# Re-timing of the LSTM cell, its output writes and residual loads, the late weight sums and the one-bank gate steps in the fused LSTM and fast-matmul kernel

A Trainium2 kernel in Tile, reviewed for correctness before it was run.

## The reference

~~~python
import numpy as np
import jax
import jax.numpy as jnp
def _softmax(x, axis=-1):
    return jax.nn.softmax(x, axis=axis)
def _gelu(x):
    return jax.nn.gelu(x, approximate=True)
def _silu(x):
    return jax.nn.silu(x)
def _sigmoid(x):
    return jax.nn.sigmoid(x)
def _layernorm(x, axis=-1, eps=1e-05):
    m = jnp.mean(x, axis=axis, keepdims=True)
    v = jnp.var(x, axis=axis, keepdims=True)
    return (x - m) / jnp.sqrt(v + eps)
def _scatter_add(tgt, idx, src, axis=0):
    return tgt.at[idx].add(src)
def _segment_sum(src, seg, n):
    return jax.ops.segment_sum(src, seg, n)
kernel_name = 'mk_cond_resid_d1_seqx_r2_26c2ff'
def setup_inputs(seed: int=0):
    np.random.seed(seed)
    _w = jnp.asarray
    def _rec_inputs():
        import jax
        import jax.numpy as jnp
        _rk = jax.random.key(seed)
        x = -0.000125 + 0.9999 * jax.random.normal(jax.random.fold_in(_rk, 1), (32, 512, 512), jnp.float32)
        _lenS = 512 - jax.random.randint(jax.random.fold_in(_rk, 7), (32,), 0, max(1, 512 // 4) + 1, jnp.int32)
        _lenS2 = 512 - jax.random.randint(jax.random.fold_in(_rk, 8), (32,), 0, max(1, 512 // 4) + 1, jnp.int32)
        cond_1024 = -0.00493535 + 1.00056 * jax.random.normal(jax.random.fold_in(_rk, 11), (32, 512), jnp.float32)
        return (x, cond_1024)
    x, cond_1024 = _rec_inputs()
    def _L0_cond_setup():
        import jax, jax.numpy as jnp
        import numpy as np
        import math
        N, T, D, H = (64, 256, 512, 512)
        def lstm_forward(x, h0, Wx, Wh, b):
            Hd = h0.shape[1]
            xW = jnp.einsum('ntd,dg->ntg', x, Wx) + b
            c0 = jnp.zeros_like(h0)
            def step(carry, xw_t):
                prev_h, prev_c = carry
                a = xw_t + prev_h @ Wh
                i = jax.nn.sigmoid(a[:, :Hd])
                f = jax.nn.sigmoid(a[:, Hd:2 * Hd])
                o = jax.nn.sigmoid(a[:, 2 * Hd:3 * Hd])
                g = jnp.tanh(a[:, 3 * Hd:])
                next_c = f * prev_c + i * g
                next_h = o * jnp.tanh(next_c)
                return ((next_h, next_c), next_h)
            (_, _), hs = jax.lax.scan(step, (h0, c0), jnp.swapaxes(xW, 0, 1))
            return jnp.swapaxes(hs, 0, 1)
        key = jax.random.key(seed)
        k1, k2, k3, k4 = jax.random.split(key, 4)
        x = jax.random.normal(k1, (N, T, D), dtype=jnp.float32)
        h0 = jax.random.normal(k2, (N, H), dtype=jnp.float32)
        Wx = jax.random.normal(k3, (D, 4 * H), dtype=jnp.float32) / math.sqrt(D)
        Wh = jax.random.normal(k4, (H, 4 * H), dtype=jnp.float32) / math.sqrt(H)
        b = jnp.zeros((4 * H,), dtype=jnp.float32)
        return {'x': x, 'h0': h0, 'Wx': Wx, 'Wh': Wh, 'b': b}
    _L0_cond_all = _L0_cond_setup()
    _L0_cond_in = {k: v for k, v in _L0_cond_all.items() if k in ('Wx', 'Wh', 'b')}
    del _L0_cond_all
    return {'x': x, 'cond_1024': cond_1024, 'L0_cond_Wx': _L0_cond_in['Wx'], 'L0_cond_Wh': _L0_cond_in['Wh'], 'L0_cond_b': _L0_cond_in['b']}
def reference(x, cond_1024, L0_cond_Wx, L0_cond_Wh, L0_cond_b):
    import jax
    import jax.numpy as jnp
    def _L0_cond_ref(x, h0, Wx, Wh, b):
        import jax, jax.numpy as jnp
        import numpy as np
        import math
        N, T, D, H = (64, 256, 512, 512)
        def lstm_forward(x, h0, Wx, Wh, b):
            Hd = h0.shape[1]
            xW = jnp.einsum('ntd,dg->ntg', x, Wx) + b
            c0 = jnp.zeros_like(h0)
            def step(carry, xw_t):
                prev_h, prev_c = carry
                a = xw_t + prev_h @ Wh
                i = jax.nn.sigmoid(a[:, :Hd])
                f = jax.nn.sigmoid(a[:, Hd:2 * Hd])
                o = jax.nn.sigmoid(a[:, 2 * Hd:3 * Hd])
                g = jnp.tanh(a[:, 3 * Hd:])
                next_c = f * prev_c + i * g
                next_h = o * jnp.tanh(next_c)
                return ((next_h, next_c), next_h)
            (_, _), hs = jax.lax.scan(step, (h0, c0), jnp.swapaxes(xW, 0, 1))
            return jnp.swapaxes(hs, 0, 1)
        return lstm_forward(x, h0, Wx, Wh, b)
    x = x + _L0_cond_ref(x, cond_1024, L0_cond_Wx, L0_cond_Wh, L0_cond_b)
    return x
_drawn_inputs = setup_inputs
def setup_inputs(seed=0):
    import zlib
    import numpy as np
    out = dict(_drawn_inputs(seed))
    spreads = {'L0_cond_b': (0.0, 0.1)}
    factors = {}
    for name, (base, spread) in spreads.items():
        noise = np.random.default_rng([zlib.crc32(name.encode()), seed]).standard_normal(out[name].shape)
        drawn = base * np.exp(spread * noise) if base else spread * noise
        out[name] = jnp.asarray(drawn.astype(out[name].dtype))
    for name, factor in factors.items():
        out[name] = (out[name] * factor).astype(out[name].dtype)
    return out
~~~

## The kernel before

This version passed the check below.

Parts that the change does not touch are left out, as marked.

~~~python
from bisect import insort
from contextlib import ExitStack
from itertools import count as count_from
import concourse.bass as bass
import concourse.tile as tile
from concourse import mybir
from concourse._compat import with_exitstack
F32 = mybir.dt.float32
AF = mybir.ActivationFunctionType
PSUM = bass.MemoryType.PSUM
DRAM = bass.MemoryType.DRAM
P = 128
B = 32
T = 512
NJ = 4
G = 4
IFG = 3 * P
ROW = 8
NROWS = T // ROW
C = 256
MO = 4
A_OPS = [('add', 2, 3), ('add', 1, 8), ('add', 0, 9), ('add', 6, 7), ('sub', 11, 0), ('sub', 6, 4), ('sub', 13, 2), ('sub', 12, 1), ('add', 1, 3), ('add', 13, 16), ('add', 5, 8), ('add', 3, 5), ('add', 4, 18), ('sub', 6, 0), ('sub', 4, 11), ('add', 5, 22), ('add', 19, 21), ('sub', 7, 19)]
A_OF = [0, 8, 0, 1, 9, 10, 11, 1, 12, 14, 15, 17, 16, 5, 13, 18, 2, 19, 20, 4, 21, 22, 23, 24, 25, 7]
B_OF = [[(2, 1), (3, 1)], [(6, 1)], [(3, 1), (0, -1)], [(4, 1), (6, 1)], [(0, 1), (6, 1)], [(0, 1)], [(1, 1), (3, 1)], [(4, 1), (7, -1)], [(1, 1), (3, 1), (4, 1), (6, 1), (5, -1), (7, -1)], [(3, 1), (0, -1)], [(4, 1), (6, 1), (5, -1), (7, -1)], [(0, 1), (7, -1)], [(4, 1), (0, -1)], [(5, 1)], [(3, 1), (7, -1)], [(1, 1), (6, 1), (2, -1)], [(2, 1), (6, -1)], [(1, 1), (6, 1), (2, -1), (5, -1)], [(2, 1), (1, -1)], [(1, 1)], [(0, 1), (2, 1), (5, 1), (7, 1), (1, -1), (3, -1), (4, -1), (6, -1)], [(1, 1), (3, 1), (7, -1)], [(7, 1)], [(1, 1), (4, 1), (6, 1), (2, -1), (5, -1), (7, -1)], [(4, 1), (7, -1)], [(5, 1), (7, 1), (1, -1), (3, -1)]]
C_OPS = [('sub', 4, 1), ('sub', 26, 3), ('sub', 26, 5), ('sub', 2, 28), ('sub', 3, 28), ('sub', 0, 29), ('sub', 29, 7), ('sub', 6, 32), ('add', 3, 32), ('sub', 33, 8), ('add', 8, 0), ('sub', 9, 27), ('add', 35, 10), ('sub', 11, 7), ('add', 37, 39), ('add', 27, 12), ('add', 39, 12), ('sub', 14, 40), ('sub', 13, 15), ('sub', 1, 15), ('sub', 16, 44), ('add', 1, 16), ('sub', 46, 17), ('sub', 45, 18), ('add', 13, 19), ('sub', 19, 49), ('sub', 20, 2), ('sub', 52, 42), ('sub', 21, 19), ('add', 6, 54), ('add', 14, 55), ('add', 14, 54), ('add', 53, 22), ('add', 55, 22), ('sub', 23, 17), ('add', 56, 60), ('add', 58, 61), ('add', 24, 61), ('add', 52, 63), ('sub', 63, 36), ('sub', 25, 57), ('sub', 25, 65)]
C_OF = [30, 38, 31, 34, 41, 48, 47, 43, 62, 50, 51, 59, 64, 66, 67, 56]
R = len(A_OF)
PAIR_A_OPS = [('add', 0, 1), ('add', 2, 3), ('add', 0, 3), ('sub', 1, 3), ('sub', 2, 0), ('sub', 5, 0), ('sub', 1, 9)]
PAIR_A_OF = [4, 5, 0, 3, 0, 6, 1, 10, 7, 8, 8, 9, 3, 5]
PAIR_B = [22, 5, 19, 12, 14, 11, 13, 1, 24, 2, 16, 26, 17, 18]
PAIR_C_OPS = [('add', 2, 6), ('add', 0, 4), ('add', 1, 4), ('add', 1, 3), ('add', 0, 3), ('add', 18, 5), ('sub', 16, 5), ('add', 19, 8), ('add', 20, 9), ('add', 2, 11), ('add', 23, 10), ('sub', 24, 12), ('add', 23, 13), ('add', 24, 13), ('add', 26, 7)]
PAIR_C_OF = [21, 14, 28, 15, 17, 25, 27, 22]
B_OF.append([(1, 1), (6, 1), (2, -1)])
PER = ROW * MO
HEAD = 6 * ROW
TAIL = 2 * ROW
NSB = (T - HEAD - TAIL) // PER
END = HEAD + NSB * PER
assert END + TAIL == T
LEAD = 25
NODES = 10
FIXED = 160
ROOM = 4300
FIRST_SUMS = 1200
BETWEEN = 1300
HEAD_ROOM = 5000
FEWER = 400
FILL_ROOM = 3000
HALF_ROOM = 1800
SPACING = 5
LATE_ORDER = (1, 0, 2, 3, (0, (0, 1)), (0, (2, 3)))
COPIED = (23, 24, 25)
SLACK = [2, 2, 2, 8]
PAIR_SLACK = [2, 6]
AHEAD = 5
RAW_FIRST = 4
# ... lines 57 to 67 left out
ROWS_AT = rows_by_use()
PAIR_ROW = 2
UNITS = (
# ... lines 71 to 75 left out
EARLY = 2
RESIDENT = (0, 1, 5)
B_AT = [B_OF.index(b) for b in B_OF]
B_OPS = [
# ... lines 80 to 120 left out
def check_sums():
    value = {b: {b: 1} for b in range(8)}
    for op in B_OPS:
        if isinstance(op, int):
            continue
        n, how, a, b = op
        total = dict(value[a])
        for block, sign in value[b].items():
            total[block] = total.get(block, 0) + (sign if how == "add" else -sign)
        value[8 + n] = {block: sign for block, sign in total.items() if sign}
    for n, terms in enumerate(B_OF):
        assert len(terms) == 1 or value[8 + B_AT[n]] == dict(terms)
check_sums()
PAIR_AT = len(UNITS)
PAIRS = len(PAIR_A_OF)
SECOND_AT = PAIR_AT + PAIRS
OFF = 16
START_STEP = HEAD - LEAD
START = START_STEP + OFF
UNIT_AT = list(range(len(UNITS)))
def second_begin(n):
    return n + n * (START - SECOND_AT - PAIRS) // PAIRS
def begin(n):
    half, at = divmod(n, R // 2)
    return PER // 2 * half + at + (at >= 5) + (at >= 9)
def streamed(n):
    return len(B_OF[n]) > 1 or B_OF[n][0][0] not in RESIDENT
LAST = START + PER * (NSB - 1) + begin(R - 1)
HALVES = LAST + 3 - OFF
LOAD_AT = (2, 14, 15)
EARLY_SUMS = (
# ... lines 152 to 156 left out
    (14, 7, 8.5, None, "sub", 3, 7),
    (18, 7, 9, 2, "sub", 2, 1),
    (17, 8, 9.5, 3, "sub", 9, 5),
    (11, 8, 10, None, "sub", 0, 7),
)
LATE_SUMS = (
    (0, 16, 17, "add", 2, 3, True),
    (4, 19, 19.9, "add", 0, 6, True),
    (3, 21, 22.5, "add", 4, 6, True),
    (10, 24, 25, "sub", 8, 5, False),
    (10, 25, 26, "sub", 8, 7, True),
    (8, 28, 29.5, "add", 8, 1, False),
    (8, 29, 31, "add", 8, 3, True),
    (23, 34, 35, "sub", 8, 3, False),
    (23, 34, 36, "sub", 8, 2, True),
    (20, 38, 39, "sub", 0, 8, False),
    (20, 38, 40, "sub", 8, 3, True),
    (6, 41, 42, "add", 1, 3, True),
    (21, 44, 45, "sub", 8, 7, True),
    (25, 47, 48, "sub", 5, 8, True),
)
SINGLES = ((23, 22, 7), (24, 1, 6))
RELEASES = ((26, 4), (27, 6), (41, 2), (43, 3), (46, 7))
SINGLES = ((23, 22, 7), (24, 1, 6))
ROWS_IN = (0, 1, 2, 11)
ROWS_FIRST = (0, 2, 4, 11)
DIRECT = (14, 12, 11)
EARLY_SINGLES = (1, 22)
XW_AT = 13
LATE_ROW = END // ROW
LATE_END = END + ROW + 4
LATE_AT = [LAST + 2 + SPACING * u for u in range(NJ + 2)]
LATE_PLAN = (
# ... lines 190 to 192 left out
    ((2, 0), (2, 1), (3, 0)),
    ((3, 1), (4, 0), (4, 1)),
)
FILL_FROM, FILL_TO = LAST + 4, T - 4 + OFF
AT_LAST = 3
WHOLE_FROM = 6
class Scheme:
    def __init__(self, mo, a_ops, a_of, b_of, c_ops, c_of, begin, late5, copied, slack):
        self.mo, self.a_ops, self.a_of, self.b_of, self.c_ops, self.c_of = mo, a_ops, a_of, b_of, c_ops, c_of
        self.begin, self.late5 = begin, late5
        r = self.r = len(a_of)
        self.node_uses = [a_of.count(v) for v in range(2 * mo + len(a_ops))]
        for _, a, b in a_ops:
# ... lines 206 to 208 left out
        for _, a, b in c_ops:
            ready.append(max(ready[a], ready[b]))
        self.by_ready = {n: [r + i for i in range(len(c_ops)) if ready[r + i] == n] for n in range(r)}
        uses = self.uses = [0] * len(ready)
# ... lines 213 to 233 left out
        for v in range(len(ready) - 1, r - 1, -1):
            n = ready[v]
            limit[v] = min(
                [limit[u] if u not in at_half else done_at(ready[u]) for u in users[v]]
                + [done_at(n) + 1 + slack[at // NJ] for at, u in enumerate(c_of) if u == v]
            )
            if v not in at_half and limit[v] < done_at(n) + 2:
                at_half.add(v)
class Run:
    def __init__(self, scheme, at, row):
        self.scheme, self.at, self.row = scheme, at, row
CYCLE = Scheme(
    MO, A_OPS, A_OF, list(range(R)), C_OPS, C_OF, begin, lambda n: n % (R // 2) in (4, 8, 12), COPIED, SLACK
)
FIRST_PAIR, SECOND_PAIR = (
    Scheme(2, PAIR_A_OPS, PAIR_A_OF, PAIR_B, PAIR_C_OPS, PAIR_C_OF, begin, lambda n: False, (), slack)
    for begin, slack in ((lambda n: n, [2, 2]), (second_begin, PAIR_SLACK))
)
RUNS = [Run(FIRST_PAIR, PAIR_AT, PAIR_ROW), Run(SECOND_PAIR, SECOND_AT, PAIR_ROW + 2)] + [
    Run(CYCLE, START + PER * sb, HEAD // ROW + MO * sb) for sb in range(NSB)
]
AT_FIRST = ((4, (4,)), (3, (2, 3)), (2, (7,)), (0, (1,)), (1, (6,)), (0, (5,)))
IN_STEPS = ((4, (4,)), (2, (7,)), (0, (1,)), (1, (6,)), (0, (5,)), (1, (5,)), (3, (2, 3)))
# ... lines 257 to 268 left out
):
    nc = tc.nc
    const = ctx.enter_context(tc.tile_pool(name="const", bufs=1))
    xpool = ctx.enter_context(tc.tile_pool(name="xpool", bufs=7))
    spool = ctx.enter_context(tc.tile_pool(name="spool", bufs=4))
    rpool = ctx.enter_context(tc.tile_pool(name="rpool", bufs=1))
    upool = ctx.enter_context(tc.tile_pool(name="upool", bufs=1))
    opool = ctx.enter_context(tc.tile_pool(name="opool", bufs=2))
    work = ctx.enter_context(tc.tile_pool(name="work", bufs=1))
    dram = ctx.enter_context(tc.tile_pool(name="dram", bufs=1, space=DRAM))
    psum = ctx.enter_context(tc.tile_pool(name="psum", bufs=1, space=PSUM))
    gates = [psum.tile([P, G * P], F32, name=f"gates_{i}") for i in range(2)]
    accs = [psum.tile([P, 2, C], F32, name=f"acc_{i}") for i in range(2)]
    p5 = psum.tile([P, 2, C], F32, name="p5")
    pps = [psum.tile([P, 2, C], F32, name=f"pp_{i}") for i in range(3)]
    bias_t = const.tile([P, G * NJ], F32, name="bias_t")
    bias_sb = const.tile([P, G * P], F32, name="bias_sb")
    h_init = const.tile([P, NJ, B], F32, name="h_init")
    wh_sb = const.tile([P, NJ, NJ, 2 * C], F32, name="wh_sb")
    raw_sb = const.tile([P, 8, 4, C], F32, name="raw_sb")
    raw = [raw_sb[:, i] for i in range(8)]
    tt_sb = const.tile([P, 8, 4, C], F32, name="tt_sb")
    tt_ = [tt_sb[:, i] for i in range(8)]
    rows, xw, stored = {}, {}, {}
    def load_row(i, a=0, b=ROW, queue=nc.sync):
        if i not in rows:
            rows[i] = xpool.tile([P, ROW, NJ, B], F32, name=f"row_{i}", tag="row")
# ... lines 296 to 300 left out
    def load_residual(t):
        m = xr[t] = xr[t + 1] = opool.tile([P, 2, NJ, B], F32, name=f"xr_{t}", tag="xr")
# ... lines 303 to 309 left out
    c_init = work.tile([P, P], F32, name="c_init", tag="c", bufs=2)
# ... lines 311 to 341 left out
    PLACE = {1: (0, 0), 5: (0, 1), 6: (0, 2), 4: (1, 0), 7: (1, 1), 2: (1, 2), 3: (1, 3)}
    kept = {
        n: (
            dram.tile([P, 3 * C], F32, name=f"keep_a_{n}"),
            dram.tile([P, 4 * C], F32, name=f"keep_b_{n}"),
# ... lines 347 to 350 left out
    def keep(n, parts):
# ... lines 352 to 356 left out
        a, b = (t.rearrange("p (n c) -> p n c", c=C) for t in kept[n])
        for to, part in zip((a[:, 0:1], a[:, 1:3], b[:, 0:2], b[:, 2:4]), parts):
            nc.sync.dma_start(out=to, in_=part)
    def parts_of(i):
        return raw[i][:, 0:1], tt_[i][:, 0:2], tt_[i][:, 2:4], raw[i][:, 2:4]
    def ring(n, name):
        return (
            rpool.tile([P, 3, C], F32, name=f"wa_{name}", tag="wa", bufs=3),
            rpool.tile([P, 4, C], F32, name=f"wb_{name}", tag="wb", bufs=4),
# ... lines 366 to 369 left out
    def sources(u):
        return parts_of(u) if isinstance(u, int) else u if len(u) == 4 else views(u)
    def combine(engine, to, how, a, b, parts):
        for part in parts:
            fn = engine.tensor_add if how == "add" else engine.tensor_sub
            fn(sources(to)[part], sources(a)[part], sources(b)[part])
    state = {}
    A_PART, B_PART, WHOLE = (0, 1), (2, 3), (0, 1, 2, 3)
    scratch = []
    def scratch_tile(i):
        return xpool.tile([P, ROW, NJ, B], F32, name=f"scratch_{i}", tag="row").rearrange("p t q b -> p (t q b)")
# ... lines 381 to 385 left out
        stored_sums.update((n, half) for half in range(2))
    storing = []
    def store_sums():
        while storing:
            dst, src = storing.pop(0)
            nc.gpsimd.dma_start(out=dst, in_=src)
    def make(n, at, by, to, how, a, b, keeps=True):
        done = []
        ahead = sums_made[:]
        sums_made.append(done)
        def part(k):
            t = to()
            combine(nc.vector, t, how, a() if callable(a) else a, b() if callable(b) else b, (k,))
            done.append(k)
            if keeps and len(t) == 4:
                dst = kept[n][k // 2].rearrange("p (n c) -> p n c", c=C)
                cut = slice(*((0, 1), (1, 3), (0, 2), (2, 4))[k])
                nc.sync.dma_start(out=dst[:, cut], in_=t[k])
            elif keeps and k % 2:
                dst, src = kept[n][k // 2], t[k // 2].rearrange("p n c -> p (n c)")
                if at < OFF:
                    nc.sync.dma_start(out=dst, in_=src)
                else:
                    storing.append((dst, src))
            if keeps and k % 2:
                stored_sums.add((n, k // 2))
        for k in range(4):
            push(
                by + k / 8,
                (1 if k == 0 else 2) * C,
                lambda k=k: part(k),
                lambda _, k=k: state["window"] >= at and len(done) == k and all(len(d) == 4 for d in ahead),
            )
    def in_ring(n):
        job = jobs[PAIR_AT + PAIR_B.index(n)]
        def to():
            if not hasattr(job, "ring"):
                job.ring = ring(None, f"make_{n}")
            return job.ring
        return to
    S = [lambda i=i: scratch[i] for i in range(5)]
    def head(v):
        state["window"] = v
        if v == 2:
            tiles = []
            for i in range(2):
                k = PAIR_ROW + 1 + i
                rows[k] = xpool.tile([P, ROW, NJ, B], F32, name=f"row_{k}", tag="row")
                tiles.append(scratch_tile(i))
            unit_free.append(rows[PAIR_ROW + 2].rearrange("p (h t) q b -> p h (t q b)", h=2))
            scratch.extend(ring(None, name) for name in ("early_0", "early_1"))
            in_ring(12)()
            extra.append(tiles[0].rearrange("p (h c) -> p h c", h=2))
            scratch.append(scratch_set(tiles[1], tiles[0]))
            spread = [upool.tile([P, 2, C], F32, name=f"early_{i}", tag="xw", bufs=4) for i in range(4)]
            scratch.append((spread[0][:, 0:1], *spread[1:]))
            late.append(tiles[1])
            for args in EARLY_SUMS:
                n, at, by, to, how, a, b = args
                make(n, at, by, S[to] if isinstance(to, int) else in_ring(n), how, *(u if u < 8 else S[u - 8] for u in (a, b)))
        if v == PAIR_AT + 4:
            pair_free.extend(
                spool.tile([P, 2, 2 * C], F32, name=f"slot_h{i}", tag="sums", bufs=2) for i in range(2)
            )
        if v == PAIR_AT + 5:
            pair_free.extend(t for t in unit_free if any(t is u for u in spare + pair_slots))
            pair_free.insert(len(pair_free) - 1, extra[0])
        if v == OFF:
            scratch.append(scratch_set(late[0], scratch_tile(2)))
            for n, at, by, how, a, b, keeps in LATE_SUMS:
                make(n, at, by, S[4], how, *(u if u < 8 else S[4] for u in (a, b)), keeps)
        for at, n, i in SINGLES:
            if v == at:
                keep_now(n, i)
        for at, i in RELEASES:
            if v == at:
                free.extend(as_slot(t[i]) for t in (raw, tt_))
        if v == SECOND_AT + 6:
            assert len(pair_free) == 6
            pair_free[:] = [t for t in pair_free if t is not extra[0]]
            for t in pair_free:
                if any(t is u for u in pair_slots):
                    node_free.extend(pair[:, e] for pair, u in zip(node_pairs[3:], pair_slots) if u is t for e in range(2))
                else:
                    free.append(t)
            pair_free.clear()
    def inner_sums(a, s):
# ... lines 473 to 483 left out
    due, order = [], count_from(0)
    def push(window, columns, fn, ready):
        insort(due, (window, next(order), columns, fn, ready))
    def run_due(v, room):
        i = spent = 0
        while i < len(due):
            window, _, columns, fn, ready = due[i]
            if window > v and (columns + FIXED > room - spent or not ready(v)):
                i += 1
                continue
            assert ready(window)
            due.pop(i)
            fn()
            spent += columns + FIXED
            i = 0
        return spent
    nodes, node_uses = {}, {}
    node_pairs = [const.tile([P, 2, ROW, 2, B], F32, name=f"nodes_{i}") for i in range(NODES // 2)]
# ... lines 502 to 506 left out
    def node_done(sb, v):
# ... lines 508 to 510 left out
        if node_uses[sb, v] == 0:
            node_free.append(nodes.pop((sb, v)))
    def push_sums(job, sb, n):
        mo, a_ops, a_of = sb.scheme.mo, sb.scheme.a_ops, sb.scheme.a_of
        def want(v):
# ... lines 516 to 520 left out
            node_uses[sb, v] = sb.scheme.node_uses[v]
            def make():
                dst = nodes[sb, v] = node_free.pop(0)
                fn = nc.vector.tensor_add if how == "add" else nc.vector.tensor_sub
# ... lines 525 to 535 left out
        def push_sum(i, fn):
            def go():
                s[i] = spool.tile([P, 4, B], F32, name=f"s{i}_{sb.at}_{n}", tag=f"s{i}", bufs=(4, 6, 4, 4)[i])
# ... lines 539 to 556 left out
    count = 0
    def new_job(w, late5=False):
        nonlocal count
        job = Job()
# ... lines 561 to 590 left out
    def products(v):
# ... lines 592 to 600 left out
        for late, parts in enumerate(LATE_PLAN):
            job = jobs.get(v - late)
            for s, part in parts if job and job.w >= LATE_AT[0] else ():
                product(job, s, part)
                given[0] += 1
    def evacuate(v, room):
        taken = run_due(v - 0.5, FIRST_SUMS if room else 0)
        taken += finish_halves(v)
# ... lines 609 to 648 left out
    def copy_first(job):
        job.pu = upool.tile([P, 2, C], F32, name=f"pu_{job.w}", tag="pu", bufs=4)
        nc.scalar.copy(job.pu[:, 0], job.acc)
    def copy_fifth(job):
        job.p5 = upool.tile([P, C], F32, name=f"p5_{job.w}", tag="p5", bufs=4)
        nc.scalar.copy(job.p5, p5[:, job.w if job.w < EARLY else 0])
    spare = [const.tile([P, 2, 2 * C], F32, name="slot")]
# ... lines 656 to 663 left out
    def store(i, j, f):
        if i not in stored:
            stored[i] = dram.tile([ROW, P, 2 * C], F32, name=f"xw_{i}", tag="xw", bufs=8)
# ... lines 667 to 669 left out
    def store_half(i, h, js, f):
        if i not in stored:
            stored[i] = dram.tile([ROW, P, 2 * C], F32, name=f"xw_{i}", tag="xw", bufs=8)
# ... lines 673 to 777 left out
    def flat(bank):
        return bank if len(bank.shape) == 2 else bank.rearrange("p n c -> p (n c)")
    def direct(t, bank, qs=range(4), cols=slice(0, 2 * C)):
        i, a = divmod(t, ROW)
        for q in qs:
            k, e = divmod(q, 2)
            for j in range(NJ):
# ... lines 785 to 791 left out
                )
    def keep_direct(t, bank, room):
        xw[t] = room
        nc.vector.tensor_add(xw[t], flat(bank), bias_sb)
# ... lines 796 to 800 left out
    def tail_room():
        if not node_free:
            f = free.pop(0)
            node_free.extend(f[:, e].rearrange("p (t e b) -> p t e b", t=ROW, e=2) for e in range(2))
        return node_free.pop(0).rearrange("p t e b -> p (t e b)")
    def tail_products(v):
        if v <= FILL_FROM:
# ... lines 808 to 812 left out
        goal = given[1] + (total - 2 * AT_LAST - given[1]) * (v - FILL_FROM) // (FILL_TO - FILL_FROM)
        goal = min(goal, total - 2 * AT_LAST + AT_LAST * max(0, v - FILL_TO))
        while pieces and given[0] < goal:
            t, q, cols = pieces.pop(0)
            if t == T - 1:
                direct_half(q, cols)
# ... lines 819 to 822 left out
            if q == NJ - 1 and cols.stop == 2 * C:
                whole.append(t)
    def fill_bias(t):
        xw[t] = upool.tile([P, G * P], F32, name=f"xw_{t}", tag="xw", bufs=4)
        nc.scalar.copy(xw[t], bias_sb)
    def load_xw(t):
        i, a = divmod(t, ROW)
        nc.gpsimd.dma_start(out=xw[t], in_=stored[i][a], accum_op=mybir.AluOpType.add)
    halves = gates[HALVES % 2], gates[(HALVES + 1) % 2]
    HP = P // 2
    def half(a, m):
# ... lines 834 to 837 left out
    def direct_half(q, m):
# ... lines 839 to 842 left out
        for j in range(NJ):
            nc.tensor.matmul(
                bank_half(m, T - 1)[j * B : (j + 1) * B],
                rows[i][:, a, q],
                half(raw[NJ * k + j][:, 2 * e : 2 * e + 2].rearrange("p n c -> p (n c)"), m),
                start=False,
                stop=True,
                skip_group_check=True,
            )
    def seed_half(t, m):
        if t < T - 1:
            nc.scalar.copy(bank_half(m), half(xw[t], m))
    def filling(v):
        found = 0
        for late, ss in IN_STEPS:
            job = jobs.get(v - late)
            if job and job.w < LATE_AT[0]:
                found += sum((1 if job.w >= PAIR_AT else 2) for s in ss if s != 5 or job.w5 == v)
        return found
    def in_one(t):
        return 0 < t < HALVES and filling(t + OFF) >= WHOLE_FROM
    def out_bank(t):
        return gates[t % 2 if in_one(t) else (t + 1) % 2]
    def seed_first(t):
        if t == HALVES:
            seed_half(t, 0)
        elif t < HALVES:
            end = G * P if in_one(t) and in_one(t - 1) else IFG
            nc.scalar.copy(gates[t % 2][:, 0:end], xw[t][:, 0:end])
    def seed_last(t):
        if t == HALVES:
            seed_half(t, 1)
        elif t < HALVES and not (in_one(t) and in_one(t - 1)):
            nc.scalar.copy(out_bank(t)[:, IFG:], xw[t][:, IFG:])
    def seed_next(k):
        seeds = [lambda: seed_first(k + 2), lambda: seed_last(k + 1)]
        for seed in reversed(seeds) if in_one(k + 1) else seeds:
            seed()
    state.update(c=c_init, ht=h_init)
    ig = work.tile([P, P], F32, name="ig")
    def h_part(t):
        parts = ((gates[t % 2], slice(0, IFG)), (gates[(t + 1) % 2], slice(IFG, G * P)))
        for g, cols in ((gates[t % 2], slice(0, G * P)),) if in_one(t) else parts:
            for k in range(NJ):
                for j in range(NJ):
                    nc.tensor.matmul(
                        g[j * B : (j + 1) * B, cols],
                        state["ht"][:, k, :],
                        wh_sb[:, k, j, cols],
                        start=False,
                        stop=True,
                        skip_group_check=True,
                    )
    def h_halves(t):
        for ks in ((0, 1), (2, 3)):
            for m in range(2):
                for k in ks:
                    for j in range(NJ):
                        nc.tensor.matmul(
                            bank_half(m, t)[j * B : (j + 1) * B],
                            state["ht"][:, k, :],
                            half(wh_sb[:, k, j], m),
                            start=False,
                            stop=True,
                            skip_group_check=True,
                        )
    def x_last():
        state["x"] = work.tile([P, P], F32, name="x_last")
        nc.vector.transpose(state["x"], xr[T - 1][:, 1].rearrange("p q b -> p (q b)"))
    def cell(t):
        n, tt = divmod(t, ROW)
        s = work.tile([P, G, P], F32, name=f"s_{t}", tag="s")
        fc = work.tile([P, P], F32, name=f"fc_{t}", tag="fc")
        c = work.tile([P, P], F32, name=f"c_{t}", tag="c", bufs=2)
        tc_t, h = ig, fc
        ht = work.tile([P, NJ, B], F32, name=f"ht_{t}", tag="ht", bufs=3)
        g = gates[t % 2].rearrange("p (g u) -> p g u", u=P)
        o = out_bank(t).rearrange("p (g u) -> p g u", u=P)[:, 3]
        nc.scalar.activation(s[:, 0:2], g[:, 0:2], AF.Sigmoid)
        nc.scalar.activation(s[:, 2], g[:, 2], AF.Tanh)
        nc.scalar.activation(s[:, 3], o, AF.Sigmoid)
        nc.vector.tensor_mul(fc, s[:, 1], state["c"])
        nc.vector.tensor_mul(ig, s[:, 0], s[:, 2])
        nc.vector.tensor_add(c, fc, ig)
        pieces = [slice(a * B, b * B) for a, b in (((0, 1), (1, NJ)) if in_one(t) else ((0, NJ),))]
        for u in pieces:
            nc.scalar.activation(tc_t[:, u], c[:, u], AF.Tanh)
        for u in pieces:
            nc.vector.tensor_mul(h[:, u], s[:, 3, u], tc_t[:, u])
        for u in pieces:
            nc.vector.transpose(ht.rearrange("p q b -> p (q b)")[:, u], h[:, u])
        state["c"], state["ht"] = c, ht
        put_step(t)
    def cell_halves(t):
        n, tt = divmod(t, ROW)
        s = work.tile([P, G, P], F32, name=f"s_{t}", tag="s")
        fc = work.tile([P, P], F32, name=f"fc_{t}", tag="fc")
        c = work.tile([P, P], F32, name=f"c_{t}", tag="c", bufs=2)
        ht = work.tile([P, NJ, B], F32, name=f"ht_{t}", tag="ht", bufs=3) if t < T - 1 else None
        us = [slice(m * HP, (m + 1) * HP) for m in range(2)]
        def gates_of(m):
            g, u = bank_half(m, t), us[m]
            nc.scalar.activation(s[:, 0:2, u], g[:, 0:2], AF.Sigmoid)
            nc.scalar.activation(s[:, 2, u], g[:, 2], AF.Tanh)
            nc.scalar.activation(s[:, 3, u], g[:, 3], AF.Sigmoid)
        def sums_of(m):
            u = us[m]
            nc.vector.tensor_mul(fc[:, u], s[:, 1, u], state["c"][:, u])
            nc.vector.tensor_mul(ig[:, u], s[:, 0, u], s[:, 2, u])
            nc.vector.tensor_add(c[:, u], fc[:, u], ig[:, u])
        def end_of(m):
            u = us[m]
            if t == T - 1:
                nc.vector.tensor_mul(fc[:, u], s[:, 3, u], ig[:, u])
                nc.vector.tensor_add(ig[:, u], fc[:, u], state["x"][:, u])
                return
            ks = ((2 * m, 2 * m + 1), (2 * m + 1, 2 * m + 2)) if m == 0 else ((2 * m, 2 * m + 2),)
            for a, b in ks:
                nc.vector.tensor_mul(fc[:, a * B : b * B], s[:, 3, a * B : b * B], ig[:, a * B : b * B])
            for a, b in ks:
                nc.vector.transpose(ht[:, a:b].rearrange("p q b -> p (q b)"), fc[:, a * B : b * B])
        gates_of(0)
        seed_half(t + 1, 0)
        sums_of(0)
        nc.scalar.activation(ig[:, us[0]], c[:, us[0]], AF.Tanh)
        if t == T - 1:
            gates_of(1)
            sums_of(1)
            nc.scalar.activation(ig[:, us[1]], c[:, us[1]], AF.Tanh)
            end_of(0)
            end_of(1)
            nc.sync.dma_start(out=out[n][:, tt * P : (tt + 1) * P], in_=ig)
            return
        end_of(0)
        gates_of(1)
        seed_half(t + 1, 1)
        sums_of(1)
        nc.scalar.activation(ig[:, us[1]], c[:, us[1]], AF.Tanh)
        end_of(1)
        state["c"], state["ht"] = c, ht
        put_step(t)
    def put_step(t):
        n, tt = divmod(t, ROW)
        ht = state["ht"]
        if tt % 2 == 0:
            state["oc"] = opool.tile([P, 2, NJ, B], F32, name=f"oc_{t}", tag="oc")
        (nc.gpsimd if t < T - 3 else nc.vector).tensor_add(state["oc"][:, tt % 2], xr[t][:, tt % 2], ht)
        if tt % 2 == 1 or t == T - 2:
            m = tt % 2 + 1
            nc.sync.dma_start(
                out=out[n][:, (tt + 1 - m) * P : (tt + 1) * P],
                in_=state["oc"][:, 0:m].rearrange("p t q b -> p (t q b)"),
            )
    for u, (i, j) in zip(UNIT_AT, UNITS):
        job = new_job(u)
        job.kind = (i, j)
    for run in RUNS:
        for n in range(run.scheme.r):
            job = new_job(run.at + run.scheme.begin(n), run.scheme.late5(n))
            job.kind = (run, n)
    for w, j in zip(LATE_AT, LATE_ORDER):
        job = new_job(w, True)
        job.kind = (None, j)
        job.acc, job.pp = jobs[LATE_AT[0]].acc, jobs[LATE_AT[0]].pp
    head_sums = {}
    def prepare(v):
# ... lines 1009 to 1014 left out
        if i not in head_sums:
            both = spool.tile([P, 4, 4, 2, B], F32, name=f"s_h{i}", tag="sums", bufs=2)
# ... lines 1017 to 1024 left out
    def announce(v):
        while later and later[0] <= v + AHEAD:
            job = jobs[later.pop(0)]
            describe(job, *job.kind)
    def describe_half(job, h, js):
        row = LATE_ROW + 1
        if not late_half:
            def begin():
                f = free.pop(0).rearrange("p k (g t b) -> p k g t b", g=8, t=2)
                for k in range(2):
                    made, more = inner_sums(half_block(raw_block(row, k), h), f[:, k, 0:4])
                    late_half.append(made)
                    half_ops.extend(more)
                half_ops.pop(0)()
            for m in range(8):
                push(
                    job.w - 3 + m / 4,
                    P // 2,
                    lambda m=m: begin() if m == 0 else half_ops.pop(0)(),
                    lambda v, m=m: v >= job.w - 3 and (len(half_ops) == 8 - m or m == 0),
                )
# ... lines 1046 to 1048 left out
    def describe_late(job, j):
        def make(i):
            def begin():
                if not late_pairs:
                    assert len(node_free) == NODES
                    node_free.clear()
                    late_pairs.extend(node_pairs)
                tt_[i] = late_pairs.pop(0).rearrange("p m t e b -> p (m t e b)").rearrange("p (n c) -> p n c", c=C)
                ops.extend(t_sums(i))
                ops.pop(0)()
# ... lines 1059 to 1116 left out
    def fetch(v):
        job = jobs.get(v + 2)
        if job and LATE_AT[0] > job.w >= PAIR_AT and job.kept:
            assert {(job.factor, 0), (job.factor, 1)} <= stored_sums, (v, job.factor)
            job.ring = [rpool.tile([P, 3, C], F32, name=f"wa_{job.w}", tag="wa", bufs=3), None]
            nc.sync.dma_start(out=job.ring[0].rearrange("p n c -> p (n c)"), in_=job.kept[0])
        job = jobs.get(v)
        if job and LATE_AT[0] > job.w >= PAIR_AT and job.kept:
            job.ring[1] = rpool.tile([P, 4, C], F32, name=f"wb_{job.w}", tag="wb", bufs=4)
# ... lines 1126 to 1128 left out
        for i in [i for i in range(8) if i not in RESIDENT][2 * (v - LAST) - 2 : 2 * (v - LAST)] if v > LAST else ():
# ... lines 1130 to 1132 left out
            else:
                raw[i] = rpool.tile([P, 4, C], F32, name=f"raw_again_{i}", tag="wb", bufs=4)
# ... lines 1135 to 1141 left out
    with tc.manual_schedule():
        warm = work.tile([P, G, P], F32, name="warm", tag="s")
# ... lines 1144 to 1161 left out
        for op in parts[0]:
            op()
        made[0].pop(0)()
        parts[1].pop(0)()
        made[0].pop(0)()
        parts[1].pop(0)()
        product(first, 5)
        copy_fifth(first)
        product(first, 6)
        made[0].pop()()
        product(first, 3)
        product(second, 1)
        copy_first(second)
        product(second, 2)
        nc.vector.tensor_add(first.pu[:, 1], first.acc, first.p5)
        parts[1].pop()()
        made[0].pop()()
        for op in (*made[1][:2], made[1][3], made[1][2]):
            op()
# ... lines 1181 to 1184 left out
        more = [op for j in range(1, NJ) for op in t_pair(j)]
        more.pop(0)()
        nc.vector.tensor_add(second.pu[:, 1], second.acc, second.p5)
        for v in range(EARLY, OFF):
            head(v)
            if v == NJ + 2:
# ... lines 1191 to 1197 left out
            if XW_AT <= v < XW_AT + 3:
                load_xw(v - XW_AT)
            run_due(v + 1, 0)
            evacuate_at_first(v)
            for op in prepare(v):
                op()
            for op in more[: NJ + EARLY - v - (v == EARLY)]:
                more.pop(0)()
            run_due(v + 1, (FILL_ROOM if v >= 4 else FILL_ROOM // 2) if v < PAIR_AT else 0)
            products(v)
            fetch(v)
        seed_first(0)
        seed_last(0)
        seed_first(1)
        for k in range(T):
            if k % 2 == 0 and k + 2 < T:
                load_residual(k + 2)
            (h_part if k < HALVES else h_halves)(k)
            v = k + OFF
            if v < START + 14:
                head(v)
            announce(v)
            for op in prepare(v):
                op()
            room = HEAD_ROOM if v < START - 4 else ROOM if k < HALVES - 1 else HALF_ROOM
            lacks = 0
            if v < START + 8:
                lacks = sum(len(ss) for late, ss in IN_STEPS if v - late not in jobs and (late, ss) != (1, (5,)))
                room -= FEWER * lacks
            run_due(v, room - evacuate(v, room))
            products(v)
            tail_products(v)
            if k + 3 < LATE_END:
                load_xw(k + 3)
            store_sums()
            fetch(v)
            if k == T - 2:
                x_last()
            if k + 4 < LATE_END and lacks < 2:
                fill_bias(k + 4)
            (cell if k < HALVES else cell_halves)(k)
            if k + 4 < LATE_END and lacks >= 2:
                fill_bias(k + 4)
            seed_next(k)
        assert not due
_INS = ["x", "cond_1024", "L0_cond_Wx", "L0_cond_Wh", "L0_cond_b"]
def _laid_out(name, a):
# ... lines 1245 to 1259 left out
def kernel(**inputs):
# ... lines 1261 to 1264 left out
    from concourse.bass_utils import run_bass_kernel_spmd as _run
    nc = _bacc.Bacc("TRN2", target_bir_lowering=False, num_devices=1, dynamic_dma_scratch_size=1024)
    arrays, args = {}, []
    for name in _INS:
        a = _laid_out(name, _np.asarray(inputs[name]))
        arrays[f"in_{name}_dram"] = a
        args.append(nc.dram_tensor(f"in_{name}_dram", a.shape, _mybir.dt.from_np(a.dtype), kind="ExternalInput").ap())
    args.append(nc.dram_tensor("out_0_dram", (NROWS, P, ROW * P), F32, kind="ExternalOutput").ap())
# ... lines 1273 to 1282 left out
~~~

## The change

The change aims to shorten the recurrent critical path. All steps after step 0 with at least five filler products now keep their four gates in one PSUM bank, and the five-product steps run a cell split into a 32-column piece and a 96-column piece, so that the next step's first matmuls can start earlier. The residual add of steps 0 to 471 leaves GpSimd for the Vector engine; it is queued in `outgoing` together with its output store and issued when there is spare room or by `put_waiting()`, and each residual load now follows the add that frees its buffer. The late weight-block sums are spread over two steps each, half by half, with retuned windows.

~~~diff
--- before.py
+++ after.py
@@ -159,22 +159,22 @@
     (17, 8, 9.5, 3, "sub", 9, 5),
     (11, 8, 10, None, "sub", 0, 7),
 )
 LATE_SUMS = (
-    (0, 16, 17, "add", 2, 3, True),
-    (4, 19, 19.9, "add", 0, 6, True),
-    (3, 21, 22.5, "add", 4, 6, True),
-    (10, 24, 25, "sub", 8, 5, False),
-    (10, 25, 26, "sub", 8, 7, True),
-    (8, 28, 29.5, "add", 8, 1, False),
-    (8, 29, 31, "add", 8, 3, True),
-    (23, 34, 35, "sub", 8, 3, False),
-    (23, 34, 36, "sub", 8, 2, True),
-    (20, 38, 39, "sub", 0, 8, False),
-    (20, 38, 40, "sub", 8, 3, True),
-    (6, 41, 42, "add", 1, 3, True),
-    (21, 44, 45, "sub", 8, 7, True),
-    (25, 47, 48, "sub", 5, 8, True),
+    (0, 16, 16.5, "add", 2, 3, True),
+    (4, 19, 19.4, "add", 0, 6, True),
+    (3, 22, 22.9, "add", 4, 6, True),
+    (10, 25, 25.2, "sub", 8, 5, False),
+    (10, 25, 25.5, "sub", 8, 7, True),
+    (8, 28, 29, "add", 8, 1, False),
+    (8, 29, 30, "add", 8, 3, True),
+    (23, 33, 34, "sub", 8, 3, False),
+    (23, 34, 35, "sub", 8, 2, True),
+    (20, 37, 38, "sub", 0, 8, False),
+    (20, 37, 38.5, "sub", 8, 3, True),
+    (6, 41, 41.4, "add", 1, 3, True),
+    (21, 44, 44.4, "sub", 8, 7, True),
+    (25, 47, 49, "sub", 5, 8, True),
 )
 SINGLES = ((23, 22, 7), (24, 1, 6))
 RELEASES = ((26, 4), (27, 6), (41, 2), (43, 3), (46, 7))
 SINGLES = ((23, 22, 7), (24, 1, 6))
@@ -195,8 +195,10 @@
 )
 FILL_FROM, FILL_TO = LAST + 4, T - 4 + OFF
 AT_LAST = 3
 WHOLE_FROM = 6
+LESS = 300
+PUT_ROOM = 700
 class Scheme:
     def __init__(self, mo, a_ops, a_of, b_of, c_ops, c_of, begin, late5, copied, slack):
         self.mo, self.a_ops, self.a_of, self.b_of, self.c_ops, self.c_of = mo, a_ops, a_of, b_of, c_ops, c_of
         self.begin, self.late5 = begin, late5
@@ -388,9 +390,9 @@
     def store_sums():
         while storing:
             dst, src = storing.pop(0)
             nc.gpsimd.dma_start(out=dst, in_=src)
-    def make(n, at, by, to, how, a, b, keeps=True):
+    def make(n, at, by, to, how, a, b, keeps=True, lag=0):
         done = []
         ahead = sums_made[:]
         sums_made.append(done)
         def part(k):
@@ -410,12 +412,14 @@
             if keeps and k % 2:
                 stored_sums.add((n, k // 2))
         for k in range(4):
             push(
-                by + k / 8,
+                by + k // 2 * lag + k / 8,
                 (1 if k == 0 else 2) * C,
                 lambda k=k: part(k),
-                lambda _, k=k: state["window"] >= at and len(done) == k and all(len(d) == 4 for d in ahead),
+                lambda _, k=k: state["window"] >= at + k // 2 * lag
+                and len(done) == k
+                and all(len(d) > k for d in ahead),
             )
     def in_ring(n):
         job = jobs[PAIR_AT + PAIR_B.index(n)]
         def to():
@@ -452,9 +456,9 @@
             pair_free.insert(len(pair_free) - 1, extra[0])
         if v == OFF:
             scratch.append(scratch_set(late[0], scratch_tile(2)))
             for n, at, by, how, a, b, keeps in LATE_SUMS:
-                make(n, at, by, S[4], how, *(u if u < 8 else S[4] for u in (a, b)), keeps)
+                make(n, at, by, S[4], how, *(u if u < 8 else S[4] for u in (a, b)), keeps, 1)
         for at, n, i in SINGLES:
             if v == at:
                 keep_now(n, i)
         for at, i in RELEASES:
@@ -859,9 +863,9 @@
             if job and job.w < LATE_AT[0]:
                 found += sum((1 if job.w >= PAIR_AT else 2) for s in ss if s != 5 or job.w5 == v)
         return found
     def in_one(t):
-        return 0 < t < HALVES and filling(t + OFF) >= WHOLE_FROM
+        return 0 < t < HALVES and filling(t + OFF) >= 5
     def out_bank(t):
         return gates[t % 2 if in_one(t) else (t + 1) % 2]
     def seed_first(t):
         if t == HALVES:
@@ -917,23 +921,46 @@
         tc_t, h = ig, fc
         ht = work.tile([P, NJ, B], F32, name=f"ht_{t}", tag="ht", bufs=3)
         g = gates[t % 2].rearrange("p (g u) -> p g u", u=P)
         o = out_bank(t).rearrange("p (g u) -> p g u", u=P)[:, 3]
+        pieces = [slice(a * B, b * B) for a, b in (((0, 1), (1, NJ)) if in_one(t) else ((0, NJ),))]
+        if in_one(t) and filling(t + OFF) < WHOLE_FROM:
+            for u in pieces:
+                nc.scalar.activation(s[:, 0:2, u], g[:, 0:2, u], AF.Sigmoid)
+                nc.scalar.activation(s[:, 2, u], g[:, 2, u], AF.Tanh)
+                nc.scalar.activation(s[:, 3, u], o[:, u], AF.Sigmoid)
+            u, w = pieces
+            hs = ht.rearrange("p q b -> p (q b)")
+            nc.vector.tensor_mul(fc[:, u], s[:, 1, u], state["c"][:, u])
+            nc.vector.tensor_mul(ig[:, u], s[:, 0, u], s[:, 2, u])
+            nc.vector.tensor_add(c[:, u], fc[:, u], ig[:, u])
+            nc.scalar.activation(tc_t[:, u], c[:, u], AF.Tanh)
+            nc.vector.tensor_mul(fc[:, w], s[:, 1, w], state["c"][:, w])
+            nc.vector.tensor_mul(ig[:, w], s[:, 0, w], s[:, 2, w])
+            nc.vector.tensor_mul(h[:, u], s[:, 3, u], tc_t[:, u])
+            nc.vector.tensor_add(c[:, w], fc[:, w], ig[:, w])
+            nc.scalar.activation(tc_t[:, w], c[:, w], AF.Tanh)
+            nc.vector.transpose(hs[:, u], h[:, u])
+            nc.vector.tensor_mul(h[:, w], s[:, 3, w], tc_t[:, w])
+            nc.vector.transpose(hs[:, w], h[:, w])
+            state["c"], state["ht"] = c, ht
+            outgoing.append((t, ht))
+            return
         nc.scalar.activation(s[:, 0:2], g[:, 0:2], AF.Sigmoid)
         nc.scalar.activation(s[:, 2], g[:, 2], AF.Tanh)
         nc.scalar.activation(s[:, 3], o, AF.Sigmoid)
         nc.vector.tensor_mul(fc, s[:, 1], state["c"])
         nc.vector.tensor_mul(ig, s[:, 0], s[:, 2])
         nc.vector.tensor_add(c, fc, ig)
-        pieces = [slice(a * B, b * B) for a, b in (((0, 1), (1, NJ)) if in_one(t) else ((0, NJ),))]
+        put_waiting()
         for u in pieces:
             nc.scalar.activation(tc_t[:, u], c[:, u], AF.Tanh)
         for u in pieces:
             nc.vector.tensor_mul(h[:, u], s[:, 3, u], tc_t[:, u])
         for u in pieces:
             nc.vector.transpose(ht.rearrange("p q b -> p (q b)")[:, u], h[:, u])
         state["c"], state["ht"] = c, ht
-        put_step(t)
+        outgoing.append((t, ht))
     def cell_halves(t):
         n, tt = divmod(t, ROW)
         s = work.tile([P, G, P], F32, name=f"s_{t}", tag="s")
         fc = work.tile([P, P], F32, name=f"fc_{t}", tag="fc")
@@ -979,21 +1006,26 @@
         sums_of(1)
         nc.scalar.activation(ig[:, us[1]], c[:, us[1]], AF.Tanh)
         end_of(1)
         state["c"], state["ht"] = c, ht
-        put_step(t)
-    def put_step(t):
+        put_step(t, ht, nc.gpsimd if t < T - 3 else nc.vector)
+    outgoing = []
+    def put_waiting():
+        for _ in range(min(2, len(outgoing))):
+            put_step(*outgoing.pop(0), nc.vector)
+    def put_step(t, ht, engine):
         n, tt = divmod(t, ROW)
-        ht = state["ht"]
         if tt % 2 == 0:
             state["oc"] = opool.tile([P, 2, NJ, B], F32, name=f"oc_{t}", tag="oc")
-        (nc.gpsimd if t < T - 3 else nc.vector).tensor_add(state["oc"][:, tt % 2], xr[t][:, tt % 2], ht)
+        engine.tensor_add(state["oc"][:, tt % 2], xr[t][:, tt % 2], ht)
         if tt % 2 == 1 or t == T - 2:
             m = tt % 2 + 1
             nc.sync.dma_start(
                 out=out[n][:, (tt + 1 - m) * P : (tt + 1) * P],
                 in_=state["oc"][:, 0:m].rearrange("p t q b -> p (t q b)"),
             )
+        if t % 2 == 1 and t + 3 < T:
+            load_residual(t + 3)
     for u, (i, j) in zip(UNIT_AT, UNITS):
         job = new_job(u)
         job.kind = (i, j)
     for run in RUNS:
@@ -1209,10 +1241,10 @@
         seed_first(0)
         seed_last(0)
         seed_first(1)
         for k in range(T):
-            if k % 2 == 0 and k + 2 < T:
-                load_residual(k + 2)
+            if k == 0:
+                load_residual(2)
             (h_part if k < HALVES else h_halves)(k)
             v = k + OFF
             if v < START + 14:
                 head(v)
@@ -1223,9 +1255,15 @@
             lacks = 0
             if v < START + 8:
                 lacks = sum(len(ss) for late, ss in IN_STEPS if v - late not in jobs and (late, ss) != (1, (5,)))
                 room -= FEWER * lacks
-            run_due(v, room - evacuate(v, room))
+            if START - 4 <= v < LAST - 0 and filling(v - 1) < WHOLE_FROM:
+                room -= LESS
+            room -= evacuate(v, room)
+            room -= run_due(v, room)
+            while outgoing and k < HALVES and room > PUT_ROOM:
+                put_step(*outgoing.pop(0), nc.vector)
+                room -= P + FIXED
             products(v)
             tail_products(v)
             if k + 3 < LATE_END:
                 load_xw(k + 3)
@@ -1234,8 +1272,11 @@
             if k == T - 2:
                 x_last()
             if k + 4 < LATE_END and lacks < 2:
                 fill_bias(k + 4)
+            if k == HALVES:
+                put_waiting()
+                put_waiting()
             (cell if k < HALVES else cell_halves)(k)
             if k + 4 < LATE_END and lacks >= 2:
                 fill_bias(k + 4)
             seed_next(k)
~~~

## The check

The check is the build for the chip, then a run in the instruction-level simulator with its race detector on. The run must end, and the outputs must be finite and agree with the reference within bounds. The ways it can end:

A. it passes
B. a data race: two accesses to the same memory (SBUF, PSUM or DRAM) that nothing orders, a PSUM bank conflict among them
C. a semaphore race: a wait that different increments can meet, or an increment or clear that is not ordered with a wait and can change what the wait sees
D. deadlock or hang: instructions wait on each other for ever, whether the build finds the cycle, the simulator stops, or the run times out
E. NaN or inf turns up in an output or on the way
F. wrong values: finite, but they differ from the reference by more than the check allows
G. a read of memory that was never written or still holds another tile's data, or an access out of bounds
H. the build refuses the kernel: no space, an operand or instruction that the hardware rules do not allow, or a check of the builder such as low-precision accumulation
I. the chip stops the program with an error

## The review, before the run

**`ht` ring (bufs=3) against delayed `put_step`.** This is the most dangerous part. `ht_t` takes the slot of `ht_{t-3}`, so `put_step(t-3)` must be issued before `cell(t)` writes. A full cell calls `put_waiting()` before its transposes and drops up to two entries. A split cell drops none, so three split cells in a row without spare room would break the ring.

Counting `filling` over the 16-step half cycle, with gaps at offsets 5, 10 and 15 and late fifths at 4, 9 and 14, gives 5 at offsets 2, 8, 9, 13, 14 and 6 elsewhere.
- At most two split cells are adjacent.
- Worst case: after full cell 12 the queue is {12}, then {12,13}, then {12,13,14}. `ht_14` needs slot 11, already put. Cell 15 puts 12 and 13 before writing `ht_15`.
- With eight units assumed (the table is hidden), the second pair gives fives at v = 27, 30, 33, 36, 38, 41, all isolated.

**`xr` ring (2 tiles).** `load_residual(t + 3)` follows the add of odd t, the last reader of the slot it takes. The loads are 2 at k=0, then 4, 6, … 510 (from t=507). `x_last` at k=510 finds its tile. Safe.

**Handover at HALVES = 472.** Step 471 has filling 4, so it is a full cell and leaves at most two entries. The two `put_waiting()` calls at k=472 empty the queue before `cell_halves`. `oc` is still filled in time order. Safe.

**Gate banks.** `seed_first`, `seed_last`, `h_part` and `out_bank` all read the same `in_one`. With 1..470 all in one bank, `seed_first(k+2)` writes the whole of `gates[k%2]` after `cell(k)` has read it. Steps 0, 470 and 471 keep their mode, so the handover to the half banks is unchanged. Matmuls still use `start=False` on columns used before. Safe.

**Split cell arithmetic.** `tc_t` aliases `ig` and `h` aliases `fc`. `c[:, u]` is formed before the tanh overwrites `ig[:, u]`, and the `w` columns are disjoint. The DVE transpose works on 32×32 blocks, so pieces 0:32 and 32:128 are legal.

**Late sums in `S[4]`.** A deferred store must be issued by `store_sums()` before the next sum overwrites that half.
- n=3: first half forced by v=24, second by 25; n=10 may start at 25 and 26.
- n=23: forced by 36 and 37; n=20 starts at 37 and 38.
- n=20: forced by 39 and 40; n=6 starts at 41 and 42.
- Windows grow in list order for each part, so `assert ready(window)` holds for forced parts.
- The algebra still gives n=10, 8, 23, 20, 21 and 25.
- Fetch for n=6 is at v=44; the last part is forced at 43.

**Relaxed `len(d) > k`.** A successor's part 0 (416) can now slip ahead of a predecessor's part 1 (672). This would hurt if they share a scratch with a pending store, or if the successor's ring takes a slot the predecessor still reads. For 17 and 11 (at=8) the visible run has no optional room, and forced order is 9.5…9.875, then 10. The late sums of different n are separated by `at`. Some early sums are hidden.

**Least trust: `RELEASES` (43, 3) and (46, 7).** Parts 2 and 3 of n=6 now have windows 42.65 and 42.775, and of n=21 45.65 and 45.775. If room is short they run after `head` has freed `raw`/`tt_` 3 or 7, and after that step's `finish_halves`. An evacuation taking that slot first would give wrong values. The visible takers use `free.pop(0)`, while releases append at the end. Raw 4, 6 and 2 were freed earlier, so older slots should go first.

**Room.** `LESS` only delays optional work; forced windows still run. An exhausted node list at a forced window would trip an assertion, but nothing visible points there. `S[4]` lives until v≈51 instead of 49, well before the next cycle's rows are needed.

All new dependencies point backwards in program order, so no deadlock is visible.

Chances: A 80%, B 2%, C 1%, D 4%, E 1%, F 5%, G 3%, H 4%, I 0%.

Forecast: A

## The result

The version passed the check. It also gave the right result on a Trainium2 chip.

## Which parts matter

Each of these was run through the same check:

- the change without its part at lines 1213 to 1238 (from `if k % 2 == 0 and k + 2 < T:`) of the kernel before: produced NaN or inf ("output 0 (32, 512, 512): relative error nan (under 2e-2 is asked for); farthest at (0, 470, 0): nan for 1.63642418384552; 32768 of 8388608 elements are not finite")

## Why

**The hand-over at step 472 is the place the runs decide.** `HALVES` is 472: `NSB` is 14, `START` is 39, `LAST` is 485, and 485 + 3 - 16 = 472. `cell(471)` is the last full cell and ends with `outgoing.append((t, ht))`. Nothing later in trip 471 empties the queue. In trip 472 the drain is shut by `while outgoing and k < HALVES and room > PUT_ROOM`. `cell_halves` never reads `outgoing`; it calls `put_step(t, ht, ...)` for its own step. Only the two `put_waiting()` calls under `if k == HALVES:` can issue step 471.

The run without lines 1213 to 1238 left out these calls, the `LESS` cut, the drain loop with its room accounting, and the single initial `load_residual(2)`. Queue counts for that run:
- Cells 468 and 469 have a filling of 5 and are split, so they only append.
- Cell 467 leaves {467}, so the queue reaches {467, 468, 469}.
- Cell 470 (filling 6) puts 467 and 468.
- Cell 471 (filling 4) puts 469 and 470, then appends 471.

Step 470 was therefore added into its `oc` tile. The store of the pair 470 and 471 is issued only by the odd step, under `if tt % 2 == 1 or t == T - 2:`, and 471 was never put. `put_step(472)` then takes a fresh `oc`. Two steps of output stay unwritten, and the simulator fills unwritten memory with NaN: 2 × 32 × 512 = 32768 elements, starting at (0, 470, 0), exactly as the tool reports. The recurrence stayed finite because `ht` does not pass through the output.

**`ht` ring of three.** `ht_t` takes the slot of `ht_{t-3}`, so the put of t-3 must come earlier in the code. Two adjacent split cells let the queue reach three entries, and the next full cell calls `put_waiting()` before its transposes. The left-out run had no drain loop and still built and ended, which agrees with `put_waiting()` being enough. Its error was nan, so it says nothing more about the remaining values than that they were finite. Three adjacent split cells without spare room would have broken the ring (not run).

**Residual tiles.** `load_residual(t + 3)` follows the add of odd t. That add is the last reader of the pair whose slot is taken. With only the flush removed, the load of pair 474 would also be missing (not run). In the left-out run the old loop loads were back beside the new ones; their separate effect is not shown.

**Gate banks.** `h_part`, `seed_first`, `seed_last` and `out_bank` all ask the same `in_one(t)`, so one threshold moved all of them together. A literal changed in only one user could have seeded one bank and accumulated in another (not run).

**Split cell.** `tc_t` aliases `ig` and `h` aliases `fc`. For the first piece, `c[:, u]` is formed before the tanh overwrites `ig[:, u]`, and `h[:, u]` overwrites `fc[:, u]` only after the add has read it. The second piece uses disjoint columns.

**Late sums and releases.** The last two parts of sums 6 and 21 now have windows 42.65, 42.775 and 45.65, 45.775. Before, they ended at 42.375 and 45.375, so `run_due(v - 0.5, ...)` at v = 43 and v = 46 forced them first in `evacuate`. Now that call can only run them if room allows, after `RELEASES` has freed `raw` and `tt_` 3 or 7. The pass shows this schedule does not suffer. The printed code does not show by what margin.

## On a chip

The version also gave the right result on a Trainium2 chip, so that much is settled by a run. Whether the lines left out set the `has_written` bits first cannot be seen. The gates are seeded by `nc.scalar.copy` and then accumulated with `start=False`. The Trainium skill's PSUM page says that ScalarE writes never set those bits and that they persist from earlier kernels.

## The review in hindsight

The forecast was right. The step that carried most weight was "The two `put_waiting()` calls at k=472 empty the queue before `cell_halves`", and the left-out run, which dropped the drain loop as well, agrees with the count that the flush is needed. The review gave "at most two entries" there. The count gives exactly one without the drain, namely step 471. It did not say what the lost entry would cost: the pair store sits in the odd step's put, so two output steps were missing in the left-out run.

The `ht` ring was counted with real step offsets (fives at 2, 8, 9, 13, 14), and that holds for steps 468 and 469.

The place given the least trust, `RELEASES`, was a fair suspicion and did no harm in this schedule. The review could have sharpened it by comparing old windows with new. The old last parts fell under `run_due(v - 0.5, ...)` at the release step and the new ones do not, so a guarantee became a matter of room. It closed this by noting that `free.pop(0)` takes older entries first, which the visible code supports only in part.

## What to carry to other kernels

When an immediate write becomes an entry in a queue, list every place that empties the queue and count what is left at each change of loop mode; here one entry remained at step 472 and only an explicit flush issued it. When stores are paired, losing the entry that issues the store costs the whole pair, and here the simulator's count of non-finite elements showed it: 32768 is two steps of 32 × 512.
